# A change to a kernel

A Trainium2 kernel in raw Bass. Each change is traced through the code before it is run; then its result is given, and at the end why.

## The inputs

The reference program's inputs, by name, type and shape:

~~~text
x: float32 [2, 64, 64, 128]
L0_conv_w_qkv: float32 [128, 384]
L0_conv_pos_emb_h: float32 [127, 32]
L0_conv_pos_emb_w: float32 [127, 32]
L1_conv_w_in: float32 [128, 512]
L1_conv_conv_w: float32 [3, 3, 1, 256]
L1_conv_conv_b: float32 [256]
L1_conv_w_xproj: float32 [256, 40]
L1_conv_w_dt: float32 [8, 256]
L1_conv_b_dt: float32 [256]
L1_conv_A_log: float32 [256, 16]
L1_conv_D_param: float32 [256]
L1_conv_ln_w: float32 [256]
L1_conv_ln_b: float32 [256]
L1_conv_w_out: float32 [256, 128]
L2_attn_w_query: float32 [128, 128]
L2_attn_w_key: float32 [128, 128]
L2_attn_w_value: float32 [128, 128]
L2_ffn_sigma: float32 [16]
L2_ffn_phi: float32 [4096, 16]
L2_ffn_M_u: float32 [4, 3, 128, 128]
L2_ffn_M_phi_plus: float32 [4, 16, 128, 128]
L2_ffn_M_phi_minus: float32 [4, 16, 128, 128]
L2_ffn_log_weights: float32 [4]
L2_ffn_gumbel: float32 [4]
L3_attn_Wk: float32 [8, 64, 128]
L3_attn_Wq: float32 [8, 64, 128]
L3_attn_Wv: float32 [8, 128, 128]
L3_ffn_router_w: float32 [128, 8]
L3_ffn_router_b: float32 [8]
L3_ffn_expert_w: float32 [8, 128, 128]
L3_ffn_expert_b: float32 [8, 128]
~~~

## The kernel

This version passes the check below. Parts that the changes do not touch are left out, as marked.

~~~python
from contextlib import ExitStack
import concourse.bass as bass
from concourse import mybir
F32 = mybir.dt.float32
F32R = mybir.dt.float32r
ALU = mybir.AluOpType
ACT = mybir.ActivationFunctionType
AX = mybir.AxisListType
P = 128
BATCH = 2
SIDE = 64
L = SIDE * SIDE
TOK = BATCH * L
TW = 512
NT = TOK // TW
NTB = L // TW
KT = L // P
class Mem:
# ... lines 19 to 32 left out
    def sb(self, name, shape, dtype=F32):
        return self.stack.enter_context(self.nc.sbuf_tensor(f"{self.stage}_{name}", shape, dtype))
    def ps(self, name, shape, dtype=F32):
        return self.stack.enter_context(self.nc.psum_tensor(f"{self.stage}_ps_{name}", shape, dtype))
    def sem(self, name):
        self.held.append(self.stack.enter_context(self.nc.semaphore(f"{self.stage}_sem_{name}")))
        return self.held[-1]
# ... lines 40 to 43 left out
        self.eng, self.sem, self.n = eng, sem, 0
    def step(self, ins):
        self.n += 1
        ins.then_inc(self.sem, 1)
    def done(self):
        self.eng.wait_ge(self.sem, self.n)
    def link(self, ins):
        self.step(ins)
        self.done()
def group_norm(nc, stage, x, xn, group_mean, eps, addend=None, x_sum=None):
    with Mem(nc, stage) as m:
        xs = m.sb("x", [P, TOK])
# ... lines 56 to 88 left out
        def _(dve):
            own_chain = Chain(dve, own)
            dve.wait_ge(loaded, 16 * BATCH * (1 if more is None else 2))
            if more is not None:
                for b in range(BATCH):
                    part = slice(b * L, (b + 1) * L)
# ... lines 95 to 113 left out
            for b in range(BATCH):
                part = slice(b * L, (b + 1) * L)
# ... lines 116 to 125 left out
def layer_norm(nc, stage, x, xn, channel_mean, ident_in, eps):
    LOT = 4
    LOTS, COLS = NT // LOT, LOT * TW // P
    with Mem(nc, stage) as m:
        xs, xc, sq = m.sb("x", [P, TOK]), m.sb("centred", [P, TOK]), m.sb("square", [P, TOK])
        cm, ident = m.sb("channel_mean", [P, P]), m.sb("ident", [P, P])
# ... lines 132 to 138 left out
        def at(t):
            return slice(t * TW, (t + 1) * TW)
        @block.sync
        def _(sp):
            sp.dma_start(cm[:, :], channel_mean).then_inc(weights, 16)
            sp.dma_start(ident[:, :], ident_in).then_inc(weights, 16)
            for q in range(LOTS):
                part = slice(q * LOT * TW, (q + 1) * LOT * TW)
                sp.dma_start(xs[:, part], x[:, part]).then_inc(loaded[q], 16)
            for q in range(LOTS):
                part = slice(q * LOT * TW, (q + 1) * LOT * TW)
# ... lines 150 to 197 left out
        def _(dve):
# ... lines 199 to 202 left out
            def invert(q):
                dve.wait_ge(deviation, q + 1)
                dve.reciprocal(rstd[:, q, :], std[:, q, :]).then_inc(recip, 1)
            for t in range(NT):
# ... lines 207 to 209 left out
                dve.tensor_tensor(xc[:, at(t)], xs[:, at(t)], mean_ps[:, t % 2, :], ALU.subtract).then_inc(centred, 1)
                if t % LOT == 1 and t > LOT:
                    invert(t // LOT - 1)
# ... lines 213 to 215 left out
            invert(LOTS - 1)
# ... lines 217 to 219 left out
def bias_attention(nc, stage, xn, att, w_heads, emb_h, emb_w, cells_in, ident_in, sums, inverses):
    HEADS, D = 4, 32
    SCALE = 1.0 / float(D) ** 0.5
    QT, KC = TW // P, L // TW
    UNITS = QT * KC
    ITS = BATCH * HEADS
    GROUPS, NEAR = 4, 16
    SLOTS, LAG = 8, 3
# ... lines 228 to 244 stand in the diff
        xs = m.sb("xn", [P, L])
        w = m.sb("w", [P, 2 * P + D])
        raw_eh, raw_ew = m.sb("raw_emb_h", [P, 2 * SIDE - 1]), m.sb("raw_emb_w", [P, 2 * SIDE - 1])
# ... lines 248 to 253 stand in the diff
        r1 = m.sb("row_bias_shifted", [SIDE, TW])
        rh, rl = m.sb("row_bias_high", [SIDE, TW], F32R), m.sb("row_bias_low", [SIDE, TW], F32R)
        vv = m.sb("v_parts", [P, KT, P], F32R)
        mx64, mx = m.sb("max_by_row", [P, QT, SIDE]), m.sb("max", [P, QT])
        pt = m.sb("probs", [P, SLOTS, TW])
        ph, pl = m.sb("probs_high", [P, SLOTS, TW], F32R), m.sb("probs_low", [P, SLOTS, TW], F32R)
        dn, num, o32 = m.sb("weighed", [3 * D, TW]), m.sb("numerator", [D, TW]), m.sb("out", [D, TW])
# ... lines 261 to 267 stand in the diff
        ql_in = [m.sem("ql_in0"), m.sem("ql_in1")]
        scored, expd, weighed = m.sem("scored"), m.sem("expd"), m.sem("weighed")
        low_pool, low_dve = m.sem("low_pool"), m.sem("low_dve")
        emptied, summed, inverted, divided = m.sem("emptied"), m.sem("summed"), m.sem("inverted"), m.sem("divided")
        sum_out, sum_in, inverse_out, inverse_in, stored = (
            m.sem(n) for n in ("sum_out", "sum_in", "inverse_out", "inverse_in", "stored"))
        block = m.block()
        def f(ap):
            return ap.bitcast(F32)
        def scored_at(row, i): return row * KT + (i + 1 + 2 * KT)
        def expd_at(row, i): return row * KT + (i + 5)
        def weighed_at(row, i): return row * KT + (i + 1 + SLOTS)
        def wait_low(eng, row, i):
            if i % SLOTS == DVE_SLOT:
                eng.wait_ge(low_dve, row * ON_DVE + (i // SLOTS + 2))
            else:
                eng.wait_ge(low_pool, row * ON_POOL + (pool_tiles_before(i) + SLOTS))
        def wait_probs_free(eng, row, i):
            if i % SLOTS == DVE_SLOT:
                eng.wait_ge(low_dve, row * ON_DVE + (i // SLOTS + 1))
            else:
                eng.wait_ge(low_pool, row * ON_POOL + (pool_tiles_before(i) + 1))
        @block.sync
        def _(sp):
            for dst, src in ((raw_eh, emb_h), (raw_ew, emb_w), (ident, ident_in), (xs, cells_in)):
                sp.dma_start(dst[:], src).then_inc(const, 16)
            sp.wait_ge(tables_ok, 1)
            sp.dma_start(xs[:, :], xn[:, 0:L]).then_inc(image_in, 16)
            sp.dma_start(w[:, :], w_heads[0:P, :]).then_inc(w_in, 16)
            def copy_q(it):
# ... lines 298 to 307 stand in the diff
                    sp.dma_start(f(ql[rows, slot, :, :]), src.to_broadcast((rows.stop - rows.start, GROUPS, TW))).then_inc(ql_in[slot], 16)
            def copy_rows(it, j):
                row, slot = it * NTB + j, j % 2
                sp.wait_ge(shifted, row + 2)
                for g in range(GROUPS):
                    for first, part in ((D, rh), (D + NEAR, rl)):
                        sp.dma_start(f(ql[first:first + NEAR, slot, g, :]), f(part[g * NEAR:(g + 1) * NEAR, :])).then_inc(ql_in[slot], 16)
            def send_sums(row):
                sp.wait_ge(summed, row + 1)
                sp.dma_start(sums, dn[2 * D:2 * D + 1, :]).then_inc(sum_out, 16)
                sp.wait_ge(sum_out, row * 16 + 16)
                sp.dma_start(col[:, :], sums.rearrange("a (p c) -> (a p) c", c=QT)).then_inc(sum_in, 16)
            def spread_inverses(row):
                sp.wait_ge(inverted, row + 1)
# ... lines 322 to 330 stand in the diff
                row0 = it * NTB
                copy_common(it, 0)
                copy_rows(it, 0)
# ... lines 334 to 356 stand in the diff
            pe.sem_inc(scored, 2 * KT)
            pe.sem_inc(weighed, SLOTS)
# ... lines 359 to 416 stand in the diff
                if i == 0:
# ... lines 418 to 448 stand in the diff
                        weigh(it, j - 1, KT + i - LAG)
# ... lines 450 to 511 stand in the diff
            with pool.Fori(0, ITS * NTB) as row:
                for i in range(KT):
                    if i % SLOTS == DVE_SLOT:
                        continue
                    slot = i % SLOTS
                    pool.wait_ge(expd, expd_at(row, i))
                    pool.wait_ge(weighed, weighed_at(row, i - SLOTS))
                    pool.tensor_tensor(pl[:, slot, :], pt[:, slot, :], f(ph[:, slot, :]), ALU.subtract).then_inc(low_pool, 1)
        @block.vector
        def _(dve):
            dve.sem_inc(low_dve, 1)
            dve.sem_inc(emptied, 2)
            dve.sem_inc(divided, 1)
            dve.sem_inc(max_taken, 2)
            dve.sem_inc(shifted, 1)
            for s in ql_in:
                dve.sem_inc(s, 1)
            dve.memset(f(vv[:, :, 2 * D:P]), 1.0)
            dve.wait_ge(const, 64)
            for raw, parts in ((raw_eh, eh), (raw_ew, ew)):
# ... lines 532 to 534 left out
            for raw, parts in ((raw_eh, eh), (raw_ew, ew)):
# ... lines 536 to 539 left out
            dve.tensor_copy(k2[D:2 * D, :], xs[D:2 * D, :])
            dve.tensor_copy(k2[SIDE:P, :], xs[SIDE:P, :])
            dve.tensor_copy(km[SIDE:P, :], xs[SIDE:P, :]).then_inc(tables_ok, 1)
            chain = Chain(dve, own)
            def divide_first(row):
                o = ps[:, OUT0 + row % 2, :]
                dve.wait_ge(weighed, weighed_at(row, KT - 1))
                if row:
                    dve.wait_ge(sum_out, 16 * row)
                dve.wait_ge(emptied, row + 2)
                dve.tensor_copy(dn[:, :], o[0:3 * D, :]).then_inc(summed, 1)
                dve.wait_ge(summed, row + 1)
                dve.wait_ge(divided, row + 1)
                dve.tensor_tensor(num[:, :], dn[0:D, :], o[D:2 * D, :], ALU.add).then_inc(emptied, 1)
            def invert(row):
                dve.wait_ge(sum_in, 16 * (row + 1))
                if row:
                    dve.wait_ge(inverse_out, 16 * row)
                dve.reciprocal(rc[:, :], col[:, :]).then_inc(inverted, 1)
            def divide_last(row):
                dve.wait_ge(inverse_in, 16 * (row + 1))
                dve.wait_ge(emptied, row + 3)
                if row:
                    dve.wait_ge(stored, 16 * row)
# ... lines 564 to 581 stand in the diff
                dve.tensor_tensor(rl[:, :], r1[:, :], f(rh[:, :]), ALU.subtract).then_inc(shifted, 1)
            def take_low(row, i):
                slot = i % SLOTS
                dve.wait_ge(expd, expd_at(row, i))
                dve.wait_ge(weighed, weighed_at(row, i - SLOTS))
# ... lines 587 to 593 stand in the diff
                elif kind == "k":
                    ins = dve.scalar_tensor_tensor(k2[0:D, cols], bank[0:D, :], SCALE, f(km[0:D, cols]), ALU.mult, ALU.subtract)
                elif kind == "w":
                    if t == 0:
                        dve.wait_ge(qm_in, it * 32 + 32)
                    low, high = (q[SIDE:P, :].rearrange("p (x y) -> p y x", y=SIDE)[:, 8 * t:8 * t + 8, :] for q in (qc, qm))
# ... lines 600 to 639 stand in the diff
INNER_TILES, STATES, RANK, DIRS = 2, 16, 8, 4
W = 1024
CHUNKS = L // W
def in_chunks(steps):
    return steps.rearrange("p (q t) -> p q t", t=W)
def scan_order(image, direction):
    part, (step, _), base = list(image.ap[0]), image.ap[1], image.offset
# ... lines 647 to 650 left out
    last = base + (L - 1) * step
    strides = (SIDE, 1) if direction == 2 else (1, SIDE)
    return bass.AP(image.tensor, last, [part] + [[-s * step, SIDE] for s in strides])
def mamba_prepare(nc, stage, xn, gates, u_img, delta, du, bc, w_in, conv_w, conv_b, w_x, w_dt, b_dt, ident_in):
    PADW = SIDE + 2
    ROWS = TW // SIDE
    PE_CONV = NTB // 2
    plan = []
    for b in range(BATCH):
        for ct in range(INNER_TILES):
            plan += [(kind, b, ct, t) for kind in ("inner", "gate") for t in range(NTB)]
            plan += [("conv", b, ct, t) for t in range(PE_CONV)]
# ... lines 663 to 666 left out
    number = {job: n for n, job in enumerate(plan)}
    dve_jobs = [job for job in plan if job[0] in on_dve]
    act_jobs = []
    for job in plan:
        if job[0] not in on_dve:
# ... lines 672 to 677 left out
    with Mem(nc, stage) as m:
        xs, wi = m.sb("xn", [P, L]), m.sb("w_in", [P, 4 * P])
        cw, cb, bd = m.sb("conv_w", [P, INNER_TILES, 9]), m.sb("conv_b", [P, INNER_TILES]), m.sb("b_dt", [P, INNER_TILES])
        wx, wd, ident = m.sb("w_x", [P, INNER_TILES, 64 + RANK]), m.sb("w_dt", [RANK, INNER_TILES * P]), m.sb("ident", [P, P])
# ... lines 682 to 685 left out
        s, e, ln = m.sb("step", [P, L]), m.sb("exp", [P, L]), m.sb("log", [P, L])
        one = m.sb("one", [P, 1])
# ... lines 688 to 690 left out
        ps = m.ps("all", [P, 8, TW])
# ... lines 692 to 740 left out
        def _(pe):
            pe.wait_ge(const, 112)
            pe.wait_ge(diagonals, 18)
            for n, (kind, b, ct, t) in enumerate(plan):
                if n >= 8:
                    before = plan[n - 8]
# ... lines 747 to 750 left out
                cols, bank = slice(t * TW, (t + 1) * TW), ps[:, n % 8, :]
# ... lines 752 to 755 left out
                elif kind == "conv":
                    pe.wait_ge(act_taken, act_number["inner", b, ct, last] + 1)
                    for tap in range(9):
                        src = padded[:, ROWS * t + tap // 3:ROWS * t + tap // 3 + ROWS, tap % 3:tap % 3 + SIDE]
# ... lines 760 to 772 left out
        def _(act):
            act.wait_ge(const, 112)
            act.wait_ge(border, 1)
            for kind, b, ct, t in act_jobs:
                g = b * INNER_TILES + ct
                cols = slice(t * TW, (t + 1) * TW)
                if kind == "conv" and t >= PE_CONV:
                    act.wait_ge(convolved, (g - 1) * PE_CONV + t + 1)
                    bank = cv[:, t % 2, :]
# ... lines 782 to 877 left out
def mamba_scan(nc, stage, delta, du, bc, ys, a_log, pick_in, ident_in):
    UNITS = DIRS * STATES
    GROUPS = BATCH * INNER_TILES
    BACK = UNITS - 3 * STATES
# ... lines 882 to 885 left out
        raw_pick, pick, ident = m.sb("raw_pick", [64, 32]), m.sb("pick", [64, 32], F32R), m.sb("ident", [P, P])
# ... lines 887 to 898 left out
        weighed, summed, y_taken, stored = m.sem("weighed"), m.sem("summed"), m.sem("y_taken"), m.sem("stored")
# ... lines 900 to 902 left out
        def weighed_at(u0, u): return u0 + (u + 1 + BACK)
# ... lines 904 to 1055 left out
        xs = m.sb("x", [P, L])
# ... lines 1057 to 1176 left out
    SCALE = float(P) ** -0.5
    QT, KC = TW // P, L // TW
    UNITS = QT * KC
    BLOCKS = BATCH * NTB
    JOBS = 3 * NTB
    SLOTS = 8
    with Mem(nc, stage) as m:
        xs = m.sb("xn", [P, L])
        w = m.sb("w", [P, 3, P])
        ident, ones = m.sb("ident", [P, P]), m.sb("ones", [P, P])
        raw_first, first = m.sb("raw_first", [P, P]), m.sb("first", [P, P], F32R)
        qh, ql = m.sb("q_high", [P, L], F32R), m.sb("q_low", [P, L], F32R)
# ... lines 1189 to 1191 left out
        mx8, mx = m.sb("max_chunks", [P, QT, KC]), m.sb("max", [P, QT])
        mxw = m.sb("max_wide", [P, QT, P])
        shift = m.sb("shift", [P, 2, TW], F32R)
        pt = m.sb("probs", [P, SLOTS, TW])
        acc = m.sb("probs_sum", [P, 2, TW])
        inv, res, o = m.sb("inverse", [P, TW]), m.sb("x", [P, 2, TW]), m.sb("out", [P, 2, TW])
        ps = m.ps("all", [P, 8, TW])
        MAX0, OUT0, SUM = 3, 5, 7
        const, first_ok, ones_ok, entered = m.sem("const"), m.sem("first_ok"), m.sem("ones_ok"), m.sem("entered")
        image_in, filled, copied, taken, own = m.sem("image_in"), m.sem("filled"), m.sem("copied"), m.sem("taken"), m.sem("own")
        fetched = m.sem("fetched")
        max_filled, max_taken, wide_ok = m.sem("max_filled"), m.sem("max_taken"), m.sem("wide_ok")
        turned, shifted = m.sem("turned"), m.sem("shifted")
        scored, expd, weighed, added = m.sem("scored"), m.sem("expd"), m.sem("weighed"), m.sem("added")
        summed, inverted, scaled, done = m.sem("summed"), m.sem("inverted"), m.sem("scaled"), m.sem("done")
# ... lines 1207 to 1209 left out
        def f(ap):
            return ap.bitcast(F32)
# ... lines 1212 to 1255 left out
                def max_unit(row, u, head=False):
                    if u == 0:
                        pe.wait_ge(fetched, row + 1)
                    if u >= 2 or not head:
                        pe.wait_ge(max_taken, row * UNITS + (u - 1))
                    at = slice(u // KC * P, (u // KC + 1) * P)
                    keys = slice(u % KC * TW, (u % KC + 1) * TW)
                    pe.matmul(ps[:, MAX0 + u % 2, :], qn[:, at], kh[:, keys], start=True, stop=True).then_inc(max_filled, 1)
                def turn(row):
                    pe.wait_ge(wide_ok, row + 1)
                    for k in range(QT):
                        ins = pe.matmul(ps[:, MAX0, k * P:(k + 1) * P], mxw[:, k, :], ident[:, :], start=True, stop=True)
                    ins.then_inc(turned, 1)
                def score(row, queries, slot, i, head=False):
                    if i == 0:
                        pe.wait_ge(shifted, row + 1)
                    if i >= 3:
                        pe.wait_ge(expd, row * KT + (i - 2))
                    elif i < 2 and not head:
                        pe.wait_ge(expd, row * KT + (i - 1))
                    bank, keys = ps[:, i % 3, :], slice(i * P, (i + 1) * P)
                    pe.matmul(bank, first[:, :], shift[:, slot, :], start=True, stop=False)
                    pe.matmul(bank, kh[:, keys], qh[:, queries], start=False, stop=False)
                    pe.matmul(bank, kh[:, keys], ql[:, queries], start=False, stop=False)
                    pe.matmul(bank, kl[:, keys], qh[:, queries], start=False, stop=True).then_inc(scored, 1)
# ... lines 1281 to 1284 left out
                def attend(row, start, slot, head=False, tail=False):
                    queries, following = bass.ds(start, TW), bass.ds(start + TW, TW)
                    unit = 0
                    for i in range(KT):
                        if i == 2 and not head:
                            finish(row - 1, 1 - slot)
                        if not tail:
                            while unit < UNITS and unit < (i - 4) * 1.6:
                                max_unit(row + 1, unit)
                                unit += 1
                            if i == KT - 5:
                                turn(row + 1)
                        if i + 2 < KT:
                            score(row, queries, slot, i + 2)
                        elif not tail and i == KT - 2:
                            score(row + 1, following, 1 - slot, 0)
                        pe.wait_ge(expd, row * KT + (i + 1))
                        if i == 0:
                            pe.wait_ge(scaled, row + 1)
                        pe.matmul(ps[:, OUT0 + slot, :], v[:, i, :], pt[:, i % SLOTS, :], start=(i == 0), stop=(i == KT - 1)).then_inc(weighed, 1)
                    if tail:
                        finish(row, slot)
                    else:
                        score(row + 1, following, 1 - slot, 1)
# ... lines 1309 to 1407 left out
RANGES = 4
def spectral_prepare(nc, stage, xn, x, y0, u_tok, scales, logits_in, gumbel_in, sigma_in, m_u, ident_in, exchange_in, rank_in):
    TAPS, K = 3, 16
    with Mem(nc, stage) as m:
        pad = TAPS - 1
        xs = m.sb("xn", [P, BATCH, L + pad])
        y = m.sb("y", [P, TOK])
        ident, mu, mr = m.sb("ident", [P, P]), m.sb("m_u", [P, 4, TAPS * P]), m.sb("m_range", [P, RANGES, TAPS * P])
        ut, exchange = m.sb("u_tok", [P, TOK]), m.sb("exchange", [P, P])
        flipped, reversed_ok = m.sem("flipped"), m.sem("reversed_ok")
        z, e4, soft, hard, key, rank = (m.sb(n, [P, 4]) for n in ("logits", "exp", "soft", "hard", "key", "rank"))
# ... lines 1419 to 1422 left out
        shifted, expd, rooted = m.sem("shifted"), m.sem("expd"), m.sem("rooted")
        turned, copied, ranged, auto, added, stored, scales_ok = (
            m.sem(n) for n in ("turned", "copied", "ranged", "auto", "added", "stored", "scales_ok"))
# ... lines 1426 to 1518 left out
def spectral(nc, stage, u_tok, y0, y_out, scales_in, phi, m_phi):
    K, HALF = 16, L // 2
    CW = 256
# ... lines 1522 to 1538 left out
        ps = m.ps("all", [P, 6, TW])
# ... lines 1540 to 1545 left out
        def f(ap):
            return ap.bitcast(F32)
# ... lines 1548 to 1691 left out
        xs, res = m.sb("xn", [P, TOK]), m.sb("x", [P, TOK])
        ident, wks, wvs = m.sb("ident", [P, P]), m.sb("wk", [P, H * KQ]), m.sb("wv", [P, H * P])
# ... lines 1694 to 1702 left out
        loaded, turned, copied, grammed = (m.sem(n) for n in ("loaded", "turned", "copied", "grammed"))
# ... lines 1704 to 1780 left out
        xs, res = m.sb("xn", [P, TOK]), m.sb("x", [P, TOK])
        ident, rw, ew = m.sb("ident", [P, P]), m.sb("router_w", [P, E]), m.sb("expert_w", [P, E * P])
# ... lines 1783 to 1786 left out
        rest, hit, key, gate = (m.sb(n, [P, BLK, E]) for n in ("rest", "hit", "key", "gate"))
# ... lines 1788 to 1793 left out
        logits, gated, shifted, expd, mixed, turned, accd, turned_ok = (
            m.sem(n) for n in ("logits", "gated", "shifted", "expd", "mixed", "turned", "accd", "turned_ok"))
# ... lines 1796 to 1887 left out
        return nc.dram_tensor(name, shape, F32, kind="Internal").ap()
# ... lines 1889 to 1934 left out
    first = np.zeros((P, P), np.float32)
    first[0] = 1
# ... lines 1937 to 1945 left out
        "w_heads": np.concatenate(heads, 0), "emb_h": np.tile(i["L0_conv_pos_emb_h"].T, (4, 1)), "emb_w": np.tile(i["L0_conv_pos_emb_w"].T, (4, 1)),
        "w_in": i["L1_conv_w_in"], "conv_w": tiles(i["L1_conv_conv_w"].reshape(9, 2 * P).T), "conv_b": i["L1_conv_conv_b"].reshape(2, P).T,
# ... lines 1948 to 1971 left out
~~~

## The check

Each version is built for the chip and then run in the instruction-level simulator with its race detector on. The run must end, and the outputs must be finite and agree with the reference within bounds. A version can fail by a data race, a semaphore race, a deadlock, NaN or inf, wrong values, a read of memory that it has not written, or a refusal by the build. The simulator fills memory that was never written with NaN and refuses most reads of bytes that still belong to an earlier tile. The race detector takes semaphore waits and drains, with what follows from them, as order. Queue order serves between TensorE's matmuls and transposes, except in the row-tile case below; on another engine it does not order a compute instruction's write after an earlier compute instruction's read, whatever the distance. It also counts as data races, when nothing orders them, two engines on one PSUM bank and 32-partition quadrant, reads included; two matmuls from different row tiles of one tiling mode into one bank and quadrant; and two Pool instructions in which different Q7 cores both read or both write the same 16 partitions, the cores being counted from each operand's start partition. A wait on an engine's compute instruction covers its earlier compute instructions. Most reads of SBUF or PSUM bytes last written under another tensor's name are refused, padding included.

## Change 1, to the kernel above

~~~diff
--- before.py
+++ after.py
@@ -228,17 +228,34 @@
     DVE_SLOT = 5
     ON_DVE = KT // SLOTS
     ON_POOL = KT - ON_DVE
-    RATE = 1.28
-    jobs = [(kind, t) for kind in ("q", "k", "h", "w") for t in range(NTB)] + [("v", 0), ("v", 1)]
-    JOBS = len(jobs)
+    EARLY, READY = 12, 19
+    LAST = slice(L - TW, L)
+    plan = [(0, "q", 0), (0, "q", 1), (1, "q", 2), (2, "q", 3), (2, "q", 4), (3, "q", 5), (4, "q", 6), (4, "q", 7),
+            (5, "k", 7), (6, "k", 0), (7, "k", 1), (7, "w", 0), (8, "w", 1), (9, "w", 2), (9, "w", 3), (10, "w", 4),
+            (11, "w", 5), (11, "w", 6), (12, "w", 7), (13, "k", 2), (13, "h", 0), (14, "k", 3), (15, "h", 1), (15, "h", 2),
+            (16, "h", 3), (17, "h", 4), (17, "h", 5), (18, "k", 4), (19, "h", 6), (19, "h", 7), (22, "k", 5), (26, "k", 6),
+            (27, "v", 0), (KT, "v", 1)]
+    jobs = [(kind, t) for _, kind, t in plan]
+    place = [(3, 4, 7)[n % 3] if n < 11 else (3, 4, 5, 7)[n % 4] if n < 19 else (5, 7)[n % 2] for n in range(len(plan))]
     number = {job: n for n, job in enumerate(jobs)}
-    split_too = [job for job in jobs if job[0] != "h"]
-    SPLITS = len(split_too)
+    for kind, t, bank in (("k", 5, 5), ("k", 6, 5), ("v", 0, 7), ("v", 1, 5)):
+        place[number[kind, t]] = bank
+    before = [max((k for k in range(n) if place[k] == place[n]), default=None) for n in range(len(plan))]
+    JOBS, SPLITS = len(jobs), sum(kind != "h" for kind, _ in jobs)
+    FIRST_KEYS = (7, 0, 1, 2, 3, 4, 5, 6)
+    FIRST_UNITS = {14: 3, 15: 3, 16: 3, 17: 3, 18: 3, 19: 3, 20: 2, 21: 1, 23: 2, 24: 2, 25: 1, 27: 3, 28: 3}
     QL_LOADS = 16 * (2 + 2 * GROUPS)
-    BANKS = (0, 1, 2, 7)
-    MAX0, OUT0, TURNED_BIAS = 3, 5, 7
-    def splits_before(n):
-        return sum(job[0] != "h" for job in jobs[:n])
+    MAX0, OUT0, TURNED = 3, 5, 7
+    def splits(n):
+        return sum(kind != "h" for kind, _ in jobs[:n])
+    def units(row_in_head, i):
+        part = []
+        if row_in_head + 1 < NTB:
+            done, to_do = (EARLY, UNITS - EARLY) if row_in_head else (0, UNITS)
+            part += [(row_in_head + 1, done + u) for u in range(to_do) if u * READY // to_do == i]
+        if row_in_head + 2 < NTB and i >= KT - EARLY:
+            part.append((row_in_head + 2, i - (KT - EARLY)))
+        return part
     def pool_tiles_before(i):
         return sum(k % SLOTS != DVE_SLOT for k in range(i))
     with Mem(nc, stage) as m:
@@ -248,6 +265,7 @@
         eh, ew = m.sb("emb_h", [P, 2 * SIDE], F32R), m.sb("emb_w", [P, 2 * SIDE], F32R)
         ident = m.sb("ident", [P, P])
         km, k2 = m.sb("k_high_and_column", [P, L], F32R), m.sb("k_low_and_cell", [P, L], F32R)
+        q_last, k_last, k2_last = (m.sb(n, [P, TW], F32R) for n in ("q_of_last", "k_high_of_last", "k_low_of_last"))
         qm, qc = m.sb("q_and_column_bias", [P, L], F32R), m.sb("q_parts", [P, L], F32R)
         ql = m.sb("q_and_row_bias", [P, 2, GROUPS, TW], F32R)
         r32 = m.sb("row_bias", [SIDE, L])
@@ -261,7 +279,7 @@
         col, rc, wide = m.sb("sums", [P, QT]), m.sb("inverse", [P, QT]), m.sb("inverse_wide", [D, TW])
         ps = m.ps("all", [P, 8, TW])
         const, parts_ok, tables_ok = m.sem("const"), m.sem("parts_ok"), m.sem("tables_ok")
-        image_in, w_in, qm_in = m.sem("image_in"), m.sem("w_in"), m.sem("qm_in")
+        image_in, w_in, qm_in, last_in = m.sem("image_in"), m.sem("w_in"), m.sem("qm_in"), m.sem("last_in")
         filled, copied, split = m.sem("filled"), m.sem("copied"), m.sem("split")
         max_filled, max_taken, max_ok = m.sem("max_filled"), m.sem("max_taken"), m.sem("max_ok")
         bias_turned, turned, own, shifted = m.sem("bias_turned"), m.sem("turned"), m.sem("own"), m.sem("shifted")
@@ -298,10 +316,16 @@
                 sp.wait_ge(split, it * SPLITS + NTB)
                 sp.dma_start(f(qm[0:D, :]), f(qc[0:D, :])).then_inc(qm_in, 16)
                 sp.dma_start(f(qm[D:2 * D, :]), f(qc[2 * D:3 * D, :])).then_inc(qm_in, 16)
+            def copy_last(it):
+                sp.wait_ge(copied, (it + 1) * JOBS)
+                sp.wait_ge(split, (it + 1) * SPLITS)
+                sp.wait_ge(scored, scored_at(it * NTB, -1))
+                for dst, src in ((q_last, qm), (k_last, km), (k2_last, k2)):
+                    sp.dma_start(f(dst[:, :]), f(src[:, LAST])).then_inc(last_in, 16)
             def copy_common(it, j):
                 row, slot, cols = it * NTB + j, j % 2, slice(j * TW, (j + 1) * TW)
                 if j == 0:
-                    sp.wait_ge(split, it * SPLITS + 3 * NTB)
+                    sp.wait_ge(split, it * SPLITS + splits(number["w", NTB - 1] + 1))
                 sp.wait_ge(scored, scored_at(row, -1 - KT))
                 for rows in (slice(0, D), slice(SIDE, P)):
                     src = f(qc[rows, cols]).rearrange("p (a t) -> p a t", a=1)
@@ -322,9 +346,10 @@
                 sp.dma_start(inverses.rearrange("a (p c) -> (a p) c", c=QT), rc[:, :]).then_inc(inverse_out, 16)
                 sp.wait_ge(inverse_out, row * 16 + 16)
                 sp.dma_start(wide[:, :], inverses.to_broadcast((D, TW))).then_inc(inverse_in, 16)
-            def store(it, j):
+            def store(row):
+                it, j = row // NTB, row % NTB
                 b, h = it // HEADS, it % HEADS
-                sp.wait_ge(divided, it * NTB + j + 2)
+                sp.wait_ge(divided, row + 2)
                 sp.dma_start(att[h * D:(h + 1) * D, b * L + j * TW:b * L + (j + 1) * TW], o32[:, :]).then_inc(stored, 16)
             copy_q(0)
             for it in range(ITS):
@@ -334,23 +359,24 @@
                 for j in range(NTB):
                     if j + 1 < NTB:
                         copy_common(it, j + 1)
-                    if j >= 1:
+                    elif it + 1 < ITS:
+                        copy_q(it + 1)
+                    if row0 + j >= 1:
                         send_sums(row0 + j - 1)
                         spread_inverses(row0 + j - 1)
-                        store(it, j - 1)
-                    elif it + 1 < ITS:
-                        b, h = (it + 1) // HEADS, (it + 1) % HEADS
-                        sp.wait_ge(filled, (it + 1) * JOBS)
-                        if h == 0:
+                        store(row0 + j - 1)
+                    if j == 1:
+                        copy_last(it)
+                        if it + 1 < ITS:
+                            b, h = (it + 1) // HEADS, (it + 1) % HEADS
+                            sp.wait_ge(filled, (it + 1) * JOBS)
                             sp.dma_start(xs[:, :], xn[:, b * L:(b + 1) * L]).then_inc(image_in, 16)
-                        sp.dma_start(w[:, :], w_heads[h * P:(h + 1) * P, :]).then_inc(w_in, 16)
+                            sp.dma_start(w[:, :], w_heads[h * P:(h + 1) * P, :]).then_inc(w_in, 16)
                     if j + 1 < NTB:
                         copy_rows(it, j + 1)
-                send_sums(row0 + NTB - 1)
-                if it + 1 < ITS:
-                    copy_q(it + 1)
-                spread_inverses(row0 + NTB - 1)
-                store(it, NTB - 1)
+            send_sums(ITS * NTB - 1)
+            spread_inverses(ITS * NTB - 1)
+            store(ITS * NTB - 1)
             sp.wait_ge(stored, 16 * ITS * NTB)
         @block.tensor
         def _(pe):
@@ -359,58 +385,66 @@
             pe.wait_ge(const, 64)
             pe.wait_ge(parts_ok, 1)
             pe.wait_ge(tables_ok, 1)
-            def bank_free(it, n):
-                if n < len(BANKS):
-                    if n == 0:
-                        pe.wait_ge(expd, expd_at(it * NTB, -1))
-                    return
-                pe.wait_ge(copied, it * JOBS + (n - 3))
-                if splits_before(n - 3) > splits_before(n - 4):
-                    pe.wait_ge(split, it * SPLITS + splits_before(n - 3))
-            def prepare(it):
-                pe.wait_ge(w_in, it * 16 + 16)
-                for n, (kind, t) in enumerate(jobs):
-                    if kind == "v":
-                        break
-                    bank_free(it, n)
-                    o = ps[:, BANKS[n % 4], :]
-                    if kind in ("q", "k"):
-                        part = 0 if kind == "q" else 1
-                        ins = pe.matmul(o, w[:, part * P:(part + 1) * P], xs[:, t * TW:(t + 1) * TW], start=True, stop=True)
+            def made(it, off, n):
+                pe.wait_ge(copied, it * JOBS + (off * JOBS + n))
+                pe.wait_ge(split, it * SPLITS + (off * SPLITS + splits(n)))
+            def job(it, off, n):
+                kind, t = jobs[n]
+                needed = max(number["q", NTB - 1] + 1 if kind in ("h", "w") else 0, 0 if before[n] is None else before[n] + 1)
+                if needed:
+                    made(it, off, needed)
+                if off and before[n] is None:
+                    if place[n] == OUT0:
+                        pe.wait_ge(emptied, it * NTB + (NTB + 1))
                     else:
-                        if n == number["h", 0]:
-                            pe.wait_ge(split, it * SPLITS + NTB)
-                        for k in range(8):
-                            x = 8 * t + k
-                            if kind == "h":
-                                table, moving = eh, qc[:, x * SIDE:(x + 1) * SIDE]
-                            else:
-                                table, moving = ew, qc[:, :].rearrange("d (x y) -> d y x", y=SIDE)[:, x, :]
-                            ins = pe.matmul(o[0:SIDE, k * SIDE:(k + 1) * SIDE], table[:, SIDE - 1 - x:2 * SIDE - 1 - x], moving, start=True, stop=True)
-                    ins.then_inc(filled, 1)
-                pe.wait_ge(copied, it * JOBS + number["v", 0])
-                pe.wait_ge(split, it * SPLITS + splits_before(number["v", 0]))
-                pe.wait_ge(qm_in, it * 32 + 32)
-            def project_v(it, t):
+                        pe.wait_ge(shifted, it * NTB + (NTB + 1))
+                if n == 0:
+                    pe.wait_ge(w_in, it * 16 + (off * 16 + 16))
+                    pe.wait_ge(image_in, it * 16 + (off * 16 + 16))
+                o = ps[:, place[n], :]
+                if kind in ("q", "k"):
+                    part = 0 if kind == "q" else 1
+                    ins = pe.matmul(o, w[:, part * P:(part + 1) * P], xs[:, t * TW:(t + 1) * TW], start=True, stop=True)
+                else:
+                    for k in range(8):
+                        x = 8 * t + k
+                        if kind == "h":
+                            table, moving = eh, qc[:, x * SIDE:(x + 1) * SIDE]
+                        else:
+                            table, moving = ew, qc[:, :].rearrange("d (x y) -> d y x", y=SIDE)[:, x, :]
+                        ins = pe.matmul(o[0:SIDE, k * SIDE:(k + 1) * SIDE], table[:, SIDE - 1 - x:2 * SIDE - 1 - x], moving, start=True, stop=True)
+                ins.then_inc(filled, 1)
+            def project_v(it, off, t):
                 half, k = t // (KT // 2), t % (KT // 2)
-                ins = pe.matmul(ps[:, half, k * D:(k + 1) * D], xs[:, t * P:(t + 1) * P], w[:, 2 * P:2 * P + D], start=True, stop=True)
+                n = number["v", half]
+                if k == 0:
+                    made(it, off, before[n] + 1)
+                ins = pe.matmul(ps[:, place[n], k * D:(k + 1) * D], xs[:, t * P:(t + 1) * P], w[:, 2 * P:2 * P + D], start=True, stop=True)
                 if k == KT // 2 - 1:
                     ins.then_inc(filled, 1)
             def max_unit(row, j, u):
-                if u == 0:
-                    pe.wait_ge(shifted, row + 1)
                 pe.wait_ge(max_taken, row * UNITS + (u + 1))
                 at, keys = slice(j * TW + u // KC * P, j * TW + (u // KC + 1) * P), slice(u % KC * TW, (u % KC + 1) * TW)
                 pe.matmul(ps[:, MAX0 + u % 2, :], qm[:, at], km[:, keys], start=True, stop=True).then_inc(max_filled, 1)
+            def first_unit(it, off, u):
+                chunk = FIRST_KEYS[u // QT]
+                if u == 0:
+                    pe.wait_ge(qm_in, it * 32 + (off * 32 + 32))
+                if u % QT == 0:
+                    made(it, off, max(number["w", NTB - 1], number["k", chunk]) + 1)
+                pe.wait_ge(max_taken, it * (NTB * UNITS) + (off * NTB * UNITS + u + 1))
+                at, keys = slice(u % QT * P, (u % QT + 1) * P), slice(chunk * TW, (chunk + 1) * TW)
+                pe.matmul(ps[:, MAX0 + u % 2, :], qm[:, at], km[:, keys], start=True, stop=True).then_inc(max_filled, 1)
             def turn_bias(row, j):
+                pe.wait_ge(shifted, row + 1)
                 for k in range(QT):
                     at = slice(j * TW + k * P, j * TW + (k + 1) * P)
-                    ins = pe.matmul(ps[:, TURNED_BIAS, k * SIDE:(k + 1) * SIDE], r32[:, at], ident[0:SIDE, 0:SIDE], start=True, stop=True)
+                    ins = pe.matmul(ps[:, TURNED, k * SIDE:(k + 1) * SIDE], r32[:, at], ident[0:SIDE, 0:SIDE], start=True, stop=True)
                 ins.then_inc(bias_turned, 1)
             def turn(row):
                 pe.wait_ge(max_ok, row + 1)
                 for k in range(QT):
-                    ins = pe.matmul(ps[0:SIDE, MAX0, k * P:(k + 1) * P], mx[:, k:k + 1].to_broadcast((P, SIDE)), ident[:, :], start=True, stop=True)
+                    ins = pe.matmul(ps[0:SIDE, TURNED, k * P:(k + 1) * P], mx[:, k:k + 1].to_broadcast((P, SIDE)), ident[:, :], start=True, stop=True)
                 ins.then_inc(turned, 1)
             def score(it, j, i):
                 row, slot = it * NTB + j, j % 2
@@ -418,31 +452,55 @@
                     pe.wait_ge(ql_in[slot], it * (QL_LOADS * NTB // 2) + ((j // 2 + 1) * QL_LOADS + 1))
                 pe.wait_ge(expd, expd_at(row, i - 2 if i < 2 else i - 3))
                 o, keys, queries = ps[:, i % 3, :], slice(i * P, (i + 1) * P), slice(j * TW, (j + 1) * TW)
-                pe.matmul(o, km[:, keys], qm[:, queries], start=True, stop=False)
-                pe.matmul(o, k2[:, keys], ql[:, slot, i // (KT // GROUPS), :], start=False, stop=True).then_inc(scored, 1)
+                one, two, q_side = km[:, keys], k2[:, keys], qm[:, queries]
+                if j == NTB - 1:
+                    if i == 0:
+                        pe.wait_ge(last_in, it * 48 + 48)
+                    q_side = q_last[:, :]
+                    if i >= KT - TW // P:
+                        keys = slice(i * P - LAST.start, (i + 1) * P - LAST.start)
+                        one, two = k_last[:, keys], k2_last[:, keys]
+                pe.matmul(o, one, q_side, start=True, stop=False)
+                pe.matmul(o, two, ql[:, slot, i // (KT // GROUPS), :], start=False, stop=True).then_inc(scored, 1)
             def weigh(it, j, i):
                 row = it * NTB + j
                 wait_low(pe, row, i)
                 if i == 0:
                     pe.wait_ge(emptied, row + 1)
+                if j == 0 and i in (0, KT // 2):
+                    made(it, 0, number["v", 2 * i // KT] + 1)
                 o = ps[:, OUT0 + j % 2, :]
                 pe.matmul(o, vv[:, i, :], ph[:, i % SLOTS, :], start=(i == 0), stop=False)
                 pe.matmul(o, vv[:, i, :], pl[:, i % SLOTS, :], start=False, stop=(i == KT - 1)).then_inc(weighed, 1)
-            def attend(it, j):
-                row, unit = it * NTB + j, 0
+            def begin(it, off, i):
+                for n, (tile, kind, t) in enumerate(plan):
+                    if tile == i and kind != "v":
+                        job(it, off, n)
+                if 20 <= i < 28:
+                    for t in range(2):
+                        project_v(it, off, 2 * (i - 20) + t)
+                first = sum(count for tile, count in FIRST_UNITS.items() if tile < i)
+                for u in range(first, first + FIRST_UNITS.get(i, 0)):
+                    first_unit(it, off, u)
+                if i == 28:
+                    made(it, off, number["v", 0] + 1)
+                    turn_bias(it * NTB + off * NTB, 0)
+            def attend(it, j, following):
+                row = it * NTB + j
                 for i in range(KT):
+                    for block_of, u in units(j, i):
+                        max_unit(it * NTB + block_of, block_of, u)
                     if j + 1 < NTB:
-                        while unit < UNITS and unit < (i + 1) * RATE:
-                            max_unit(row + 1, j + 1, unit)
-                            unit += 1
                         if i == 4:
                             turn_bias(row + 1, j + 1)
-                        if i == 26:
+                        if i == READY:
                             turn(row + 1)
                     if i + 2 < KT:
                         score(it, j, i + 2)
                     elif j + 1 < NTB:
                         score(it, j + 1, i + 2 - KT)
+                    if following:
+                        begin(it, 1, i)
                     if i >= LAG:
                         weigh(it, j, i - LAG)
                     elif j:
@@ -450,62 +508,77 @@
                 if j == NTB - 1:
                     for i in range(KT - LAG, KT):
                         weigh(it, j, i)
-            def attend_all(it):
-                row0 = it * NTB
-                turn_bias(row0, 0)
-                for u in range(UNITS):
-                    max_unit(row0, 0, u)
-                    project_v(it, u)
-                turn(row0)
-                pe.wait_ge(copied, it * JOBS + JOBS)
-                pe.wait_ge(split, it * SPLITS + SPLITS)
-                for i in range(2):
-                    score(it, 0, i)
+                    if following:
+                        start(it, 1)
+            def start(it, off):
+                row = it * NTB + off * NTB
+                turn(row)
+                for t in range(KT // 2, KT):
+                    project_v(it, off, t)
+                made(it, off, number["k", 6] + 1)
+                if off:
+                    for i in range(2):
+                        score(it + 1, 0, i)
+                else:
+                    for i in range(2):
+                        score(it, 0, i)
+            for i in range(KT):
+                begin(0, 0, i)
+            start(0, 0)
+            with pe.Fori(0, ITS - 1) as it:
                 for j in range(NTB):
-                    attend(it, j)
-            with pe.Fori(0, BATCH) as b:
-                with pe.Fori(0, HEADS) as h:
-                    it = b * HEADS + h
-                    pe.wait_ge(image_in, b * 16 + 16)
-                    prepare(it)
-                    attend_all(it)
+                    attend(it, j, j == NTB - 1)
+            for j in range(NTB):
+                attend(ITS - 1, j, False)
         @block.scalar
         def _(act):
             act.sem_inc(expd, 4)
-            def prepare(it):
-                for n, (kind, t) in enumerate(jobs):
-                    cols, bank = slice(t * TW, (t + 1) * TW), ps[:, BANKS[n % 4], :]
-                    act.wait_ge(filled, it * JOBS + (n + 1))
-                    if kind == "q":
-                        if t == 0:
-                            for s in ql_in:
-                                act.wait_ge(s, it * (QL_LOADS * NTB // 2) + 1)
-                        ins = act.activation(qc[:, cols], bank, ACT.Copy)
-                    elif kind == "k":
-                        ins = act.activation(km[0:SIDE, cols], bank[0:SIDE, :], ACT.Copy, scale=SCALE)
-                    elif kind == "h":
-                        if t == 0:
-                            act.wait_ge(shifted, it * NTB + 1)
-                        ins = act.activation(r32[:, cols], bank[0:SIDE, :], ACT.Copy)
-                    elif kind == "w":
-                        dst = qm[SIDE:P, :].rearrange("p (x y) -> p y x", y=SIDE)[:, 8 * t:8 * t + 8, :]
-                        ins = act.activation(dst, bank[0:SIDE, :].rearrange("p (y x) -> p y x", x=SIDE), ACT.Copy)
-                    else:
-                        if t == 0:
-                            act.wait_ge(weighed, weighed_at(it * NTB, -1))
-                        t0 = t * KT // 2
-                        ins = act.activation(vv[:, t0:t0 + KT // 2, 0:D], ps[:, t, :].rearrange("p (t d) -> p t d", d=D), ACT.Copy)
-                    ins.then_inc(copied, 1)
-            with act.Fori(0, ITS) as it:
-                prepare(it)
-                with act.Fori(0, NTB) as j:
-                    row = it * NTB + j
-                    for i in range(KT):
-                        act.wait_ge(scored, scored_at(row, i))
-                        wait_probs_free(act, row, i)
-                        act.activation(pt[:, i % SLOTS, :], ps[:, i % 3, :], ACT.Exp)
-                        act.wait_ge(weighed, weighed_at(row, i - SLOTS))
-                        act.activation(ph[:, i % SLOTS, :], ps[:, i % 3, :], ACT.Exp).then_inc(expd, 1)
+            def take(it, off, n):
+                kind, t = jobs[n]
+                cols, bank = slice(t * TW, (t + 1) * TW), ps[:, place[n], :]
+                act.wait_ge(filled, it * JOBS + (off * JOBS + n + 1))
+                if kind == "q":
+                    if off and t == 0:
+                        for s in ql_in:
+                            act.wait_ge(s, it * (QL_LOADS * NTB // 2) + (QL_LOADS * NTB // 2 + 1))
+                    ins = act.activation(qc[:, cols], bank, ACT.Copy)
+                elif kind == "k":
+                    ins = act.activation(km[0:SIDE, cols], bank[0:SIDE, :], ACT.Copy, scale=SCALE)
+                elif kind == "h":
+                    if off and t == 0:
+                        act.wait_ge(shifted, it * NTB + (NTB + 1))
+                    ins = act.activation(r32[:, cols], bank[0:SIDE, :], ACT.Copy)
+                elif kind == "w":
+                    dst = qm[SIDE:P, :].rearrange("p (x y) -> p y x", y=SIDE)[:, 8 * t:8 * t + 8, :]
+                    ins = act.activation(dst, bank[0:SIDE, :].rearrange("p (y x) -> p y x", x=SIDE), ACT.Copy)
+                else:
+                    if off:
+                        act.wait_ge(weighed, weighed_at(it * NTB + (NTB - 1), KT // 2 - 1 if t == 0 else KT - 1))
+                    t0 = t * KT // 2
+                    ins = act.activation(vv[:, t0:t0 + KT // 2, 0:D], bank.rearrange("p (t d) -> p t d", d=D), ACT.Copy)
+                ins.then_inc(copied, 1)
+            def exponentials(row, i):
+                act.wait_ge(scored, scored_at(row, i))
+                wait_probs_free(act, row, i)
+                act.activation(pt[:, i % SLOTS, :], ps[:, i % 3, :], ACT.Exp)
+                act.wait_ge(weighed, weighed_at(row, i - SLOTS))
+                act.activation(ph[:, i % SLOTS, :], ps[:, i % 3, :], ACT.Exp).then_inc(expd, 1)
+            def block_of(row):
+                for i in range(KT):
+                    exponentials(row, i)
+            for n in range(JOBS):
+                take(0, 0, n)
+            with act.Fori(0, ITS - 1) as it:
+                with act.Fori(0, NTB - 1) as j:
+                    block_of(it * NTB + j)
+                for i in range(KT):
+                    exponentials(it * NTB + (NTB - 1), i)
+                    for n, (tile, kind, t) in enumerate(plan):
+                        if tile == i - 1:
+                            take(it, 1, n)
+                take(it, 1, number["v", 1])
+            with act.Fori((ITS - 1) * NTB, ITS * NTB) as row:
+                block_of(row)
         @block.gpsimd
         def _(pool):
             pool.sem_inc(low_pool, SLOTS - 1)
@@ -564,18 +637,19 @@
                 dve.tensor_tensor(o32[:, :], num[:, :], wide[:, :], ALU.mult).then_inc(divided, 1)
             def reduce_unit(row, u):
                 dve.wait_ge(max_filled, row * UNITS + (u + 1))
-                dst = mx64[:, u // KC, u % KC * (TW // SIDE):(u % KC + 1) * (TW // SIDE)]
+                tile, chunk = (u // KC, u % KC) if row % NTB else (u % QT, FIRST_KEYS[u // QT])
+                dst = mx64[:, tile, chunk * (TW // SIDE):(chunk + 1) * (TW // SIDE)]
                 dve.tensor_reduce(dst, ps[:, MAX0 + u % 2, :].rearrange("p (x y) -> p x y", y=SIDE), AX.X, ALU.max).then_inc(max_taken, 1)
             def take_maxima(row):
                 dve.wait_ge(max_taken, row * UNITS + UNITS + 2)
                 dve.wait_ge(bias_turned, row + 1)
-                turned_bias = ps[:, TURNED_BIAS, 0:QT * SIDE].rearrange("p (t x) -> p t x", x=SIDE)
+                turned_bias = ps[:, TURNED, 0:QT * SIDE].rearrange("p (t x) -> p t x", x=SIDE)
                 chain.link(dve.tensor_tensor(mx64[:, :, :], mx64[:, :, :], turned_bias, ALU.add))
                 dve.tensor_reduce(mx[:, :], mx64[:, :, :], AX.X, ALU.max).then_inc(max_ok, 1)
             def shift(row):
                 j = row % NTB
                 dve.wait_ge(turned, row + 1)
-                chain.link(dve.tensor_tensor(r1[:, :], r32[:, j * TW:(j + 1) * TW], ps[0:SIDE, MAX0, :], ALU.subtract))
+                chain.link(dve.tensor_tensor(r1[:, :], r32[:, j * TW:(j + 1) * TW], ps[0:SIDE, TURNED, :], ALU.subtract))
                 if row:
                     dve.wait_ge(ql_in[(row - 1) % 2], ((row - 1) // 2 + 1) * QL_LOADS + 1)
                 chain.link(dve.tensor_copy(rh[:, :], r1[:, :]))
@@ -587,7 +661,7 @@
                 dve.tensor_tensor(pl[:, slot, :], pt[:, slot, :], f(ph[:, slot, :]), ALU.subtract).then_inc(low_dve, 1)
             def split_job(it, kind, t):
                 n = number[kind, t]
-                cols, bank = slice(t * TW, (t + 1) * TW), ps[:, BANKS[n % 4], :]
+                cols, bank = slice(t * TW, (t + 1) * TW), ps[:, place[n], :]
                 dve.wait_ge(copied, it * JOBS + (n + 1))
                 if kind == "q":
                     ins = dve.tensor_tensor(qc[SIDE:P, cols], bank[SIDE:P, :], f(qc[SIDE:P, cols]), ALU.subtract)
@@ -600,40 +674,34 @@
                     ins = dve.tensor_tensor(low, bank[0:SIDE, :].rearrange("p (y x) -> p y x", x=SIDE), f(high), ALU.subtract)
                 else:
                     t0 = t * KT // 2
-                    ins = dve.tensor_tensor(vv[:, t0:t0 + KT // 2, D:2 * D], ps[:, t, :].rearrange("p (t d) -> p t d", d=D),
+                    ins = dve.tensor_tensor(vv[:, t0:t0 + KT // 2, D:2 * D], bank.rearrange("p (t d) -> p t d", d=D),
                                             f(vv[:, t0:t0 + KT // 2, 0:D]), ALU.subtract)
                 ins.then_inc(split, 1)
+            def head(it, tile_of_job):
+                work = [(tile_of_job(tile) + 1.5 + n / 100, split_job, it, kind, t) for n, (tile, kind, t) in enumerate(plan) if kind != "h"]
+                u = 0
+                for tile, count in FIRST_UNITS.items():
+                    for k in range(count):
+                        work.append((tile_of_job(tile) + 1 + k / 10, reduce_unit, it * NTB, u))
+                        u += 1
+                return work + [(tile_of_job(29.5), take_maxima, it * NTB), (tile_of_job(KT + 0.5), shift, it * NTB)]
+            def in_order(work):
+                for _, step, *at in sorted(work, key=lambda part: part[0]):
+                    step(*at)
+            in_order(head(0, lambda tile: tile))
             for it in range(ITS):
-                row0 = it * NTB
-                if it:
-                    divide_first(row0 - 1)
-                for t in range(NTB):
-                    split_job(it, "q", t)
-                if it:
-                    invert(row0 - 1)
-                for t in range(NTB):
-                    split_job(it, "k", t)
-                if it:
-                    divide_last(row0 - 1)
-                for t in range(NTB):
-                    split_job(it, "w", t)
-                for u in range(UNITS):
-                    reduce_unit(row0, u)
-                    if u == UNITS // 2 + 2:
-                        split_job(it, "v", 0)
-                take_maxima(row0)
-                split_job(it, "v", 1)
-                shift(row0)
                 for j in range(NTB):
-                    row = row0 + j
+                    row = it * NTB + j
                     work = [(i + 1.6, take_low, row, i) for i in range(DVE_SLOT, KT, SLOTS)]
-                    if j:
-                        work += [(3.3, divide_first, row - 1), (11.3, invert, row - 1), (18.3, divide_last, row - 1)]
+                    if row:
+                        work += [(3.3, divide_first, row - 1), (11.3, invert, row - 1), (16.3, divide_last, row - 1)]
+                    for i in range(KT):
+                        work += [(i + 0.8 + 0.05 * k, reduce_unit, it * NTB + block_of, u) for k, (block_of, u) in enumerate(units(j, i))]
                     if j + 1 < NTB:
-                        work += [(u / RATE, reduce_unit, row + 1, u) for u in range(UNITS)]
-                        work += [(26.01, take_maxima, row + 1), (26.4, shift, row + 1)]
-                    for _, step, *at in sorted(work, key=lambda part: part[0]):
-                        step(*at)
+                        work += [(READY + 0.1, take_maxima, row + 1), (READY + 0.3, shift, row + 1)]
+                    elif it + 1 < ITS:
+                        work += head(it + 1, lambda tile: tile)
+                    in_order(work)
             divide_first(ITS * NTB - 1)
             invert(ITS * NTB - 1)
             divide_last(ITS * NTB - 1)
~~~

### Trace

1. Hunks in order.
 - Constants: `plan`, `place`, `before`, `units`, `FIRST_UNITS`. Jobs now use banks 3, 4, 5 and 7, and the order is q, k, w with h late.
 - Buffers: `q_last`, `k_last`, `k2_last`, and semaphore `last_in`.
 - SP: `copy_last`, an earlier `copy_q`, `store(row)`, and an xs load for every head.
 - PE: `made`, `job`, `first_unit`, `begin`, `start`. `turn` moves to bank 7.
 - ACT: `take` interleaved with the exponentials.
 - DVE: `head`, `in_order`, and bank names from `place`.

2. Places by number:
 - q0..q7, k7, k0, k1 (0–10) use 3,4,7,3,4,7,3,4,7,3,4.
 - w0..w7 (11–18) use 7,3,4,5,7,3,4,5.
 - k2=19 uses 7, h0=20 uses 5, k3=21 uses 7, and so on alternately. k5=30 and k6=31 use 5, v0=32 uses 7, v1=33 uses 5.
 
 The first job in bank 5 is w3, with `before` None. It waits for `emptied >= it*8+9`. `emptied` starts at 2 and `divide_first(row 6)` brings it to 9, so the last reader of bank 5 is done. Block 7 itself accumulates in bank 6. The first uses of banks 3, 4 and 7 wait for `shifted >= 9`, which `shift(7)` reaches from 1. Its `turned` and `max_taken` waits cover the maxima.

3. Can `weigh(it+1,0,0)` overwrite bank 5 while DVE still splits v1? `made(..., number["v",0]+1)` asks only for 33 jobs, and v1 is the 34th. In block 0, however, `units(0,1)` gives u=2 and u=3, since u*19//32 is 1. `max_unit(row 1, u=2)` waits for `max_taken >= 32+3`. The count starts at 2 and stands at 34 after row 0, so `reduce_unit(row 1, 0)` must have run. DVE issues that after the whole previous `in_order`, v1's split included. PE meets this wait at i=1 and weighs at i=3. ACT's read is covered by `expd` through `low_pool`. No race.

4. Is any in-order wait cyclic in block 7? A split has key tile+1.5+n/100 and a reduction tile+1.
 - `first_unit` 28 at tile 27 needs k6 (tile 26, key 27.81). The reductions of tile 27 have keys from 28.0, and earlier ones are already filled.
 - At tile 28, unit 31 needs reduction 29 (key 29.0), behind v0's split (28.82). ACT takes v0 after exponential 28. PE has issued score 30 and weigh 24, and the v0 weight is filled by i=27.
 - Job 29 (tile 19) needs job 27 (tile 18, key 19.77), and DVE before that has only reductions of tile 18.
 
 The counts of `FIRST_UNITS` sum to 32. SP's `copy_q` waits for q splits (last key 5.57) before `send_sums`, and `invert` stands at 11.3. No cycle appears.

5. Are keys overwritten under a score? At `begin(i)` scores up to i+2 are issued. k0 at tile 6 replaces key tiles 0–3, k1 at 7 replaces 4–7, k4 at 18 replaces 16–19 with score 20 issued, and k6 at 26 replaces 24–27 with 28 issued. k7 comes at tile 5, but key tiles 28–31 of block 7 come from `k_last` and `k2_last`. `q_side` is `q_last`, so w and `copy_q` may change qm. `copy_last` follows `send_sums(row0)`. That implies weighed scores, hence PE's `qm_in` wait, so qm's DMA has landed. It also waits for `scored` up to the previous head's end. Score 0 of block 7 waits for `last_in >= it*48+48`, three DMAs of 16.

6. Maxima: reductions for row+1 end near key 18.85, and `take_maxima` follows at 19.1. Early reductions of row+2 start at 20.8, behind `shift`, whose `turned` wait follows from `max_ok`. So the rewrite of `mx64` is ordered after its read. Bank 7 serves the turned bias, then the turned maximum after `max_ok`, then the next bias after `shifted`. Ordered.

7. The new job order against the contents of qc. ACT copies all rows, `ins = act.activation(qc[:, cols], bank, ACT.Copy)`. DVE then turns the lower half into remainders, `qc[SIDE:P, cols] = bank[SIDE:P, :] - f(qc[SIDE:P, cols])`. Both bias jobs contract over all 128 rows. For h, `table, moving = eh, qc[:, x * SIDE:(x + 1) * SIDE]`.
 
 The w split has `low, high = (q[SIDE:P, :]... for q in (qc, qm))` and writes `low = bank[0:SIDE] - high`. It overwrites qc rows 64–127, at columns y in 8t..8t+7 for every x.

8. Does this matter between w jobs? w0 writes y=0..7 and w1 reads y=8..15. The sets are disjoint, so later w jobs still find query remainders.

9. Does it matter for h? Earlier the order was q, k, h, w, so h0..h7 were filled before w overwrote rows 64–127. Now w0..w7 are numbers 11–18 and h0 is 20. h0 has `before` 18 (bank 5), so `made(it, off, 19)` waits for every w split. On every schedule, in every head, all 64 columns y of qc rows 64–127 then hold the column bias's low parts. No line restores them before h, and `copy_common` in fact relies on finding them there.

10. Could the tables be zero in rows 64–127? `emb_h` and `emb_w` are tiled four times over P rows, and one loop header covers `(raw_eh, eh), (raw_ew, ew)`. The lines that fill them are left out. The query remainder is kept in rows 64–127, and the contraction is the only use h makes of it. The row bias therefore most likely loses its low query term and gains unrelated low column biases times the table. The operands were written and ordered, so neither NaN nor race follows. The same wrong `r32` feeds both the turned bias for the maximum and `r1`, so the softmax stays finite with shifted row weights. The error is of remainder size, and whether it exceeds the bound depends on bounds not printed. The kernel's splitting into high and low parts suggests a tight one.

11. Weighing: banks, counts and queues close as traced. The riskiest ordering, bank 5 at v1, closes by the `max_taken` wait. What remains certain is the h contraction over qc rows already replaced by w. The forecast is finite but wrong values, with doubt about the error's size and the unseen table rows.

Verdict before the run: it gives wrong values (chance of passing: 30 in 100).

### Result

The version passed the check.

## Why change 1 passed

A near version deadlocked:

~~~text
DeadlockException: Deadlock detected!
simulate(): machine quiescent with 33 timeline(s) still parked — deadlock:
  core 0 I-168: parked on SemWait { wait: SyncWait { sync_type: semaphore, id: 127, ant_name: Some("l0_sem_shifted"), wait_mode: sem_ge_imm, wait_value: Some(2), wait_reg: None }, receive_overhead_ns: 0 }
  core 0 I-1817: parked on SemWait { wait: SyncWait { sync_type: semaphore, id: 120, ant_name: Some("l0_sem_split"), wait_mode: sem_ge_imm, wait_value: Some(20), wait_reg: None }, receive_overhead_ns: 29 }
[cut]
~~~

From that version to this one (the hunks that bear on the fault; 4 others are left out):

~~~diff
--- before.py
+++ after.py
@@ -472,7 +473,19 @@
                 pe.matmul(o, vv[:, i, :], ph[:, i % SLOTS, :], start=(i == 0), stop=False)
                 pe.matmul(o, vv[:, i, :], pl[:, i % SLOTS, :], start=False, stop=(i == KT - 1)).then_inc(weighed, 1)
+            def begin(it, off, i):
+                for n, (tile, kind, t) in enumerate(plan):
+                    if tile == i and kind != "v":
+                        job(it, off, n)
+                if 20 <= i < 28:
+                    for t in range(2):
+                        project_v(it, off, 2 * (i - 20) + t)
+                first = sum(count for tile, count in FIRST_UNITS.items() if tile < i)
+                for u in range(first, first + FIRST_UNITS.get(i, 0)):
+                    first_unit(it, off, u)
+                if i == 28:
+                    made(it, off, number["v", 0] + 1)
+                    turn_bias(it * NTB + off * NTB, 0)
             def attend(it, j, following):
                 row = it * NTB + j
-                first_done = 0
                 for i in range(KT):
                     for block_of, u in units(j, i):
@@ -521,13 +523,6 @@
                     for i in range(2):
                         score(it, 0, i)
-            for n, (kind, t) in enumerate(jobs):
-                if kind != "v":
-                    job(0, 0, n)
-            for u in range(UNITS):
-                first_unit(0, 0, u)
-                if u < KT // 2:
-                    project_v(0, 0, u)
-            made(0, 0, number["v", 0] + 1)
-            turn_bias(0, 0)
+            for i in range(KT):
+                begin(0, 0, i)
             start(0, 0)
             with pe.Fori(0, ITS - 1) as it:
@@ -684,9 +679,9 @@
                 ins.then_inc(split, 1)
             def head(it, tile_of_job):
-                work = [(tile_of_job(tile) + 2.2 + n / 100, split_job, it, kind, t) for n, (tile, kind, t) in enumerate(plan) if kind != "h"]
+                work = [(tile_of_job(tile) + 1.5 + n / 100, split_job, it, kind, t) for n, (tile, kind, t) in enumerate(plan) if kind != "h"]
                 u = 0
                 for tile, count in FIRST_UNITS.items():
                     for k in range(count):
-                        work.append((tile_of_job(tile) + 0.9 + k / 10, reduce_unit, it * NTB, u))
+                        work.append((tile_of_job(tile) + 1 + k / 10, reduce_unit, it * NTB, u))
                         u += 1
                 return work + [(tile_of_job(29.5), take_maxima, it * NTB), (tile_of_job(KT + 0.5), shift, it * NTB)]
~~~

The easiest place to break is the head start, where PE and DVE feed each other. In the near version the prologue issued every non-v job before any `first_unit`. Job 21 (k3, bank 7) follows job 19 (k2), so `made` needs `split` 20. DVE sorted k2's split at 13 + 2.2 + 0.19 = 15.39, behind the first reduction at 14 + 0.9 = 14.9. By then 19 splits stood (w7 at 14.38), and that reduction waited for a maximum PE had not issued. This matches the parked wait on `l0_sem_split` for 20, likely PE's; the wait on `shifted` for 2 is likely SP's `copy_rows`, a consequence.

Now `tile_of_job(tile) + 1.5 + n / 100` puts k2's split at 14.69, before the reduction at 15.0. `for i in range(KT): begin(0, 0, i)` issues units tile by tile. Both are needed: `begin` still places k3 before tile 14's units, and with all jobs first, later splits would still lie behind reductions whose units PE had not issued (not run). The rule comes from the code: each queue stops at its own waits.

The h jobs do read qc rows 64–127 after w rewrote them. The pass shows only that any error stayed within bounds; its size was not measured.

On a chip. No chip run of this version is shown, and a pass in the simulator leaves that open.

The trace in hindsight. The false step is the forecast in step 11, "finite but wrong values", and the verdict drawn from it. The pass does not refute step 10's "most likely loses its low query term"; it shows only that any such error stayed within the bounds. The order in steps 7 to 9 recounts correctly, yet certainty that w's splits come first was turned into a likely failure without a size. The printed code shows that only remainders are exchanged: `qc[SIDE:P, cols]` held query minus its F32R high part, and w stores bank minus the high column bias. The high query rows stay intact, and step 10 itself noted that the same `r32` feeds both the maximum and `r1`. That called for an estimate against the bound, not a majority forecast. Whether the table rows make the term matter is not printed.

Step 4 reached the right conclusion with sound numbers, but took no pair at tile 14 and never walked the prologue `head(0, ...)`. There k2's split at 14.69 against the reduction at 15.0 is the order the near version had reversed.

To carry over. When two engines' work is re-sorted by keys, compare for each bank reuse the key of the freeing split with the first reduction whose matmul is issued after the waiting job, in the prologue as well as in the loop. When stale data touches only a low-part correction, estimate its size before forecasting wrong values.
